# A change to a kernel

A Trainium2 kernel in raw Bass. Each change is traced through the code before it is run; then its result is given, and at the end why.

## The inputs

From the reference program:

~~~python
kernel_name = 'mk_xattn_ffn_d2_seqx_r8_b74d92'
~~~

The reference program's inputs, by name, type and shape:

~~~text
x: float32 [8, 128, 128]
ctx_1024: float32 [8, 128, 128]
L0_xattn_Wq1: float32 [128, 512]
L0_xattn_Wk1: float32 [128, 512]
L0_xattn_Wv1: float32 [128, 512]
L0_xattn_Wq2: float32 [128, 512]
L0_xattn_Wk2: float32 [128, 512]
L0_xattn_Wv2: float32 [128, 512]
L0_xattn_alpha_attn: float32 []
L0_xattn_Wout: float32 [512, 128]
L0_xattn_bout: float32 [128]
L0_ffn_Wg: float32 [128, 8]
L0_ffn_We: float32 [128, 128]
L0_ffn_be: float32 [128]
L1_xattn_Wq: float32 [128, 512]
L1_xattn_Wk: float32 [128, 512]
L1_xattn_Wv: float32 [128, 512]
L1_xattn_Wo: float32 [512, 128]
L1_xattn_bo: float32 [128]
L1_ffn_router_w: float32 [8, 128]
L1_ffn_W1: float32 [8, 128, 512]
L1_ffn_b1: float32 [8, 512]
L1_ffn_W2: float32 [8, 512, 128]
L1_ffn_b2: float32 [8, 128]
~~~

## The kernel

This version passes the check below. Parts that the changes do not touch are left out, as marked.

~~~python
from contextlib import ExitStack
import concourse.bass as bass
from concourse import mybir
ALU = mybir.AluOpType
ACT = mybir.ActivationFunctionType
AX = mybir.AxisListType
F32 = mybir.dt.float32
BF16 = mybir.dt.bfloat16
I32 = mybir.dt.int32
U32 = mybir.dt.uint32
F16 = mybir.dt.float16
EPS = 1e-5
def two_layers(nc, x, ctx_1024, L0_xattn_Wq1, L0_xattn_Wk1, L0_xattn_Wv1, L0_xattn_Wq2, L0_xattn_Wk2,
               L0_xattn_Wv2, L0_xattn_alpha_attn, L0_xattn_Wout, L0_xattn_bout, L0_ffn_Wg, L0_ffn_We,
               L0_ffn_be, L1_xattn_Wq, L1_xattn_Wk, L1_xattn_Wv, L1_xattn_Wo, L1_xattn_bo,
               L1_ffn_router_w, L1_ffn_W1, L1_ffn_b1, L1_ffn_W2, L1_ffn_b2, out):
    NT, P, D = x.shape
    INNER = L0_xattn_Wq1.shape[1]
    DH = 64
    H = INNER // DH
    C = INNER // P
    E = L0_ffn_Wg.shape[1]
    FF = L1_ffn_W1.shape[2]
    FC = FF // P
    T = NT * P
    SCALE = float(DH) ** -0.5
    CAP0 = T // E
    CAP1 = -(-(T * 5) // (E * 4))
    REM = CAP1 - P
    GR = -(-(E - 1) * REM // P)
    ST = E - 1 + GR
    PER = P // REM
    FAR = 2048.0
    ROW = 2 * D
# ... lines 35 to 37 left out
    with ctx:
        def sb(name, shape, dt=F32):
            return ctx.enter_context(nc.sbuf_tensor(name, shape, dt))
        def sems(names):
            return [ctx.enter_context(nc.semaphore(n)) for n in names.split()]
        m0, m1, s_even, s_odd, t_even, t_odd, o_a, o_b = [
            ctx.enter_context(nc.psum_tensor(n, [P, 512], F32))
            for n in ("m0", "m1", "s_even", "s_odd", "t_even", "t_odd", "o_a", "o_b")]
        s_bank, t_bank = (s_even, s_odd), (t_even, t_odd)
        def chunks(bank):
            return bank[:, :].rearrange("p (c n) -> p c n", c=C)
        ident = sb("ident", [P, P])
        ones = sb("ones", [P, P], BF16)
        before = sb("before", [P, P], BF16)
# ... lines 52 to 57 left out
        token = sb("token", [P, 2, NT])
        b20_x = sb("b20_x", [P, NT, D])
        wq1, wk1, wv1, wq2, wk2, wv2, wq, wk, wv = [
            sb(n, [D, INNER]) for n in "wq1 wk1 wv1 wq2 wk2 wv2 wq wk wv".split()]
        wout = sb("wout", [P, C, D])
        wo = sb("wo", [P, C, D])
        we_wg = sb("we_wg", [D, D + E])
        rw_rows = sb("rw_rows", [E, D])
        rw_t = sb("rw_t", [D, E])
        w1 = sb("w1", [D, E, FF])
        w2 = sb("w2", [P, E, FC, D])
        b1_rows = sb("b1_rows", [E * FC, P])
        b1_t = sb("b1_t", [P, E * FC])
        b2_rows = sb("b2_rows", [E, D])
        b2_t = sb("b2_t", [D, E])
        bout_b, be_b, bo_b, b20_b = [sb(n, [P, D]) for n in "bout_b be_b bo_b b20_b".split()]
        alpha = sb("alpha", [P, 4])
        x_in = sb("x_in", [P, D])
        ctx_in = sb("ctx_in", [P, D])
        stat_n, mv_n, rstd_n = sb("stat_n", [P, 6]), sb("mv_n", [P, 2]), sb("rstd_n", [P, 2])
        xn = sb("xn", [P, D])
        xc_t = sb("xc_t", [D, 2, P])
        xb = sb("xb", [P, D])
        q1, k1, q2, k2 = [sb(n, [P, C, P]) for n in "q1 k1 q2 k2".split()]
        v1, v2 = [sb(n, [P, H, DH]) for n in "v1 v2".split()]
        probs = sb("probs", [P, 2, C, P])
        probs_t = sb("probs_t", [P, 2, C, P])
        low = sb("low", [P, 2, C])
        wsum = sb("wsum", [P, 2, C])
        rsum = sb("rsum", [P, 2, C])
        att_at = sb("att_at", [P, C, P])
# ... lines 89 to 122 left out
        s_idx = sb("s_idx", [P, ST], U32)
        prob_row = sb("prob_row", [P, T])
        ahead = sb("ahead", [P, NT, T], BF16)
        ties = sb("ties", [P, NT, P], BF16)
        hid0 = sb("hid0", [P, FC, T])
        acc = sb("acc", [P, NT, D])
        xg = sb("xg", [P, ST, ROW])
        xg_t = sb("xg_t", [D, E - 1, CAP1])
        hid = sb("hid", [P, 2, FC, CAP1])
        y_t = sb("y_t", [D, E - 1, P])
        y_last = sb("y_last", [D, E - 1, REM])
        y_rows = sb("y_rows", [P, ST, D])
        rows_dram = nc.dram_tensor("rows_dram", [T, ROW], F32, kind="Internal").ap()
        x_in_s, ctx_in_s, alpha_in, wq2_in, wk1_in, wv1_in, wq1_in, wk2_in, wv2_in, wv_in = sems(
            "x_in_s ctx_in_s alpha_in wq2_in wk1_in wv1_in wq1_in wk2_in wv2_in wv_in")
        bout_in, small_in, late_a_in, stage_b_in, w1_in, w2_in = sems(
            "bout_in small_in late_a_in stage_b_in w1_in w2_in")
        const_s, alpha_exp, alpha_s, rw_mm, small_s = sems(
            "const_s alpha_exp alpha_s rw_mm small_s")
        n_mv, n_rstd, n_xn, n_mm, n_sb, xb_s = sems(
            "n_mv n_rstd n_xn n_mm n_sb xb_s")
        q2_mm, q2_sb, k1_mm, k1_sb, v1_mm, v1_sb, q1_mm, q1_sb, k2_mm, k2_sb, v2_mm, v2_sb = sems(
            "q2_mm q2_sb k1_mm k1_sb v1_mm v1_sb q1_mm q1_sb k2_mm k2_sb v2_mm v2_sb")
        kl_mm, kl_sb, vl_mm, vl_sb, vl_moved = sems("kl_mm kl_sb vl_mm vl_sb vl_moved")
        d1_mm, d2_mm, dl_mm, d1_low, d2_low, dl_low, d1_exp, d2_exp, dl_exp = sems(
            "d1_mm d2_mm dl_mm d1_low d2_low dl_low d1_exp d2_exp dl_exp")
        d1_rec, d2_rec, dl_rec, d1_w, d2_w, dl_w = sems("d1_rec d2_rec dl_rec d1_w d2_w dl_w")
        d1_tmm, d2_tmm, dl_tmm = sems("d1_tmm d2_tmm dl_tmm")
        d1_tsb = sems("d1_tsb_even d1_tsb_odd")
        d2_tsb = sems("d2_tsb_even d2_tsb_odd")
        dl_tsb = sems("dl_tsb_even dl_tsb_odd")
        oa_mm, oa_sb, x1_mm, x1_s = sems("oa_mm oa_sb x1_mm x1_s")
        def half(n, par):
            return 2 * n - 1 + par
        def both(n):
            return 2 * n
# ... lines 159 to 171 left out
        hid0_mm, hid0_sb, y0_mm, b20_x_s, acc_s, acc_out, xgt_mm, xgt_sb = sems(
            "hid0_mm hid0_sb y0_mm b20_x_s acc_s acc_out xgt_mm xgt_sb")
        xg_in = sems("xg0_in xg1_in xg2_in xg3_in xg4_in xg5_in xg6_in xg7_in xg8_in")
        hid_mm, hid_sb_act, hid_sb_dve, yt_mm, yt_sb, yr_mm, yr_sb, out_s = sems(
            "hid_mm hid_sb_act hid_sb_dve yt_mm yt_sb yr_mm yr_sb out_s")
        block = ctx.enter_context(nc.Block())
        def before_d1(k, c, d2_s, dl_s):
            return (dl_s, k - 1) if c else (d2_s, k)
# ... lines 180 to 182 left out
        GATHER_FOR = [[0, 7], [1], [2], [3], [4, 8], [5], [6]]
        GATHERS = [j for js in GATHER_FOR for j in js]
        ROWS_OF = {1: [0], 2: [1], 3: [2], 4: [3, 7], 5: [4], 6: [5], 7: [6, 8]}
        ROWS = [j for e in range(1, E) for j in ROWS_OF[e]]
        def rows_used(j):
            return (E - 1 - PER) * REM if j == E else P
        def experts_of(j):
            e0 = PER * (j - (E - 1))
            return slice(e0, min(e0 + PER, E - 1))
        @block.sync
        def _(sp):
            sp.dma_start(x_in[:, :], x[0]).then_inc(x_in_s, 16)
            sp.dma_start(wq2[:, :], L0_xattn_Wq2).then_inc(wq2_in, 16)
            sp.dma_start(wk1[:, :], L0_xattn_Wk1).then_inc(wk1_in, 16)
            sp.dma_start(wv1[:, :], L0_xattn_Wv1).then_inc(wv1_in, 16)
            sp.dma_start(wq1[:, :], L0_xattn_Wq1).then_inc(wq1_in, 16)
            sp.dma_start(wk2[:, :], L0_xattn_Wk2).then_inc(wk2_in, 16)
            sp.dma_start(wv[:, :], L1_xattn_Wv).then_inc(wv_in, 16)
            sp.dma_start(wv2[:, :], L0_xattn_Wv2).then_inc(wv2_in, 16)
            sp.dma_start(wk[:, :], L1_xattn_Wk).then_inc(late_a_in, 16)
            sp.dma_start(wout[:, :, :], L0_xattn_Wout.rearrange("(c p) n -> p c n", p=P)).then_inc(late_a_in, 16)
            sp.dma_start(be_b[:, :], L0_ffn_be.rearrange("(a d) -> a d", a=1).broadcast_to([P, D])).then_inc(stage_b_in, 16)
            sp.dma_start(we_wg[:, 0:D], L0_ffn_We).then_inc(stage_b_in, 16)
            sp.dma_start(we_wg[:, D:D + E], L0_ffn_Wg).then_inc(stage_b_in, 16)
            sp.dma_start(bo_b[:, :], L1_xattn_bo.rearrange("(a d) -> a d", a=1).broadcast_to([P, D])).then_inc(stage_b_in, 16)
            sp.dma_start(wq[:, :], L1_xattn_Wq).then_inc(stage_b_in, 16)
            sp.dma_start(wo[:, :, :], L1_xattn_Wo.rearrange("(c p) n -> p c n", p=P)).then_inc(stage_b_in, 16)
            sp.dma_start(b20_b[:, :], L1_ffn_b2[0:1, :].broadcast_to([P, D])).then_inc(w2_in, 16)
            w1_d = L1_ffn_W1.rearrange("e p f -> p e f")
            w2_d = L1_ffn_W2.rearrange("e (c p) n -> p e c n", p=P)
            sp.dma_start(w1[:, 0, :], w1_d[:, 0, :]).then_inc(w1_in, 16)
            sp.dma_start(w2[:, 0, :, :], w2_d[:, 0, :, :]).then_inc(w2_in, 16)
            rows_to = rows_dram.rearrange("(t p) d -> p t d", p=P)
            def next_tile(n):
                sp.wait_ge(n_xn, n)
                sp.wait_ge(xb_s, n)
                sp.dma_start(x_in[:, :], x[bass.ds(n, 1)].rearrange("a p d -> (a p) d")).then_inc(x_in_s, 16)
                sp.wait_ge(n_mm, n)
                sp.dma_start(ctx_in[:, :], ctx_1024[bass.ds(n, 1)].rearrange("a p d -> (a p) d")).then_inc(ctx_in_s, 16)
                sp.dma_start(w1[:, bass.ds(n, 1), :].rearrange("p a f -> p (a f)"),
                             w1_d[:, bass.ds(n, 1), :].rearrange("p a f -> p (a f)")).then_inc(w1_in, 16)
                sp.dma_start(w2[:, bass.ds(n, 1), :, :].rearrange("p a c n -> p (a c) n"),
                             w2_d[:, bass.ds(n, 1), :, :].rearrange("p a c n -> p (a c) n")).then_inc(w2_in, 16)
            next_tile(1)
            next_tile(2)
            with sp.Fori(3, NT) as n:
                next_tile(n)
                sp.wait_ge(x3_all_s, n - 2)
                sp.wait_ge(h_all_s, n - 2)
                sp.dma_start(rows_to[:, bass.ds(n - 3, 1), :].rearrange("p a d -> p (a d)"),
                             rows_all[:, bass.ds(n - 3, 1), :].rearrange("p a d -> p (a d)")).then_inc(rows_stored, 16)
            sp.wait_ge(x3_all_s, NT - 2)
            sp.wait_ge(h_all_s, NT - 2)
            sp.dma_start(rows_to[:, NT - 3, :], rows_all[:, NT - 3, :]).then_inc(rows_stored, 16)
            sp.wait_ge(c_h, NT - 1)
            sp.dma_start(rows_to[:, NT - 2, :], rows_all[:, NT - 2, :]).then_inc(rows_stored, 16)
            sp.wait_ge(c_h, NT)
            sp.dma_start(rows_to[:, NT - 1, :], rows_all[:, NT - 1, :]).then_inc(rows_stored, 16)
            for g in range(2):
                sp.wait_ge(acc_s, g + 1)
                sp.dma_start(out.rearrange("t p d -> p t d")[:, 4 * g:4 * g + 4, :],
                             acc[:, 4 * g:4 * g + 4, :]).then_inc(acc_out, 16)
            sp.wait_ge(acc_out, 32)
        @block.gpsimd
        def _(pool):
            nc.gpsimd.memset(ident[:, :], 0.0).then_inc(const_s, 1)
            nc.gpsimd.memset(ones[:, :], 1.0).then_inc(const_s, 1)
            nc.gpsimd.memset(minus_half[:, :], -0.5).then_inc(const_s, 1)
            nc.gpsimd.memset(eps_col[:, :], EPS).then_inc(const_s, 1)
            pool.wait_ge(const_s, 4)
            nc.gpsimd.affine_select(out=ident[:, :], in_=ident[:, :], compare_op=ALU.not_equal, fill=1.0, base=0,
                                    pattern=[[-1, P]], channel_multiplier=1).then_inc(const_s, 1)
            def rstd(mv, r, mv_s, r_s, n):
                pool.wait_ge(mv_s, both(n))
                nc.gpsimd.tensor_tensor(r[:, 0:1], mv[:, 1:2], eps_col[:, :], ALU.add).then_inc(r_s, 1)
                pool.wait_ge(r_s, both(n) - 1)
                nc.gpsimd.tensor_tensor(r[:, 1:2], r[:, 0:1], minus_half[:, :], ALU.pow).then_inc(r_s, 1)
            def residual(k):
                pool.wait_ge(x_in_s, 16 * (k + 1))
                nc.gpsimd.tensor_tensor(xb[:, :], x_in[:, :], bout_b[:, :], ALU.add).then_inc(xb_s, 1)
            rstd(mv_n, rstd_n, n_mv, n_rstd, 1)
            pool.dma_start(alpha[:, 0:1], L0_xattn_alpha_attn.rearrange("(a b) -> a b", a=1).broadcast_to([P, 1])).then_inc(alpha_in, 16)
            nc.gpsimd.affine_select(out=before[:, :], in_=ones[:, :], compare_op=ALU.is_gt, fill=0.0, base=0,
                                    pattern=[[1, P]], channel_multiplier=-1).then_inc(const_s, 1)
            nc.gpsimd.memset(pick_sum[:, :], 0.0).then_inc(const_s, 1)
            for e in range(E):
                nc.gpsimd.memset(first_first[:, e:e + 1], float(E - e)).then_inc(const_s, 1)
            pool.wait_ge(bout_in, 16)
            residual(0)
            def count_choice(n):
                pool.wait_ge(loc_mm, n)
                nc.gpsimd.tensor_tensor(pick_sum[:, :], pick_sum[:, :], pick[:, :], ALU.add).then_inc(pick_sum_s, 1)
            def x2_and_bias(n, c):
                pool.wait_ge(x2_s, n)
                if c:
                    pool.wait_ge(x3_s, n - 1)
                nc.gpsimd.tensor_tensor(xb2[:, :], x2[:, :], bo_b[:, :], ALU.add).then_inc(xb2_s, 1)
            def move_vl(n, c):
                pool.wait_ge(vl_sb, n)
                if c:
                    pool.wait_ge(ob_mm, n - 1)
                nc.gpsimd.tensor_tensor(pool_carrier[:, :], eps_col[:, :], eps_col[:, :], ALU.add)
                nc.gpsimd.tensor_copy(vl[:, :, :], vl_next[:, :, :]).then_inc(vl_moved, 1)
            def step(k, b, c, nxt):
                nA, nB, nC = k + 1, k, k - 1
# ... lines 288 to 296 left out
                if c:
                    pool.wait_ge(x3_s, nC)
                    nc.gpsimd.tensor_copy(rows_all[:, bass.ds(k - 2, 1), D:2 * D].rearrange("p a d -> p (a d)"),
                                          x3[:, :]).then_inc(x3_all_s, 1)
                if b:
                    move_vl(nB, c)
                if c:
                    pool.wait_ge(c_h, nC)
                    nc.gpsimd.tensor_copy(rows_all[:, bass.ds(k - 2, 1), 0:D].rearrange("p a d -> p (a d)"),
                                          h_c[:, :]).then_inc(h_all_s, 1)
                    pool.wait_ge(ct_sb, nC)
                    nc.gpsimd.tensor_copy(ht_all[:, bass.ts(k - 2, P)], h_ct[:, :]).then_inc(ht_all_s, 1)
                rstd(mv_b, rstd_b, b_mv, b_rstd, nA)
                if nxt:
                    pool.wait_ge(x1_s, nA)
                    residual(k + 1)
            step(0, False, False, True)
# ... lines 314 to 317 left out
            nc.gpsimd.iota(ranks_of[:, :], [[1, CAP1]], base=0, channel_multiplier=0,
                           allow_small_or_imprecise_dtypes=True).then_inc(const_s, 1)
            nc.gpsimd.memset(pick_id[:, :, :, :], 0.0).then_inc(const_s, 1)
            pool.wait_ge(stage_b_in, 96)
            step(1, True, False, True)
            with pool.Fori(2, NT - 1) as k:
# ... lines 324 to 328 left out
            x2_and_bias(NT, True)
            pool.wait_ge(w2_in, 16 * (NT + 1))
            pool.wait_ge(x3_all_s, NT - 2)
            for t in range(NT - 1):
                nc.gpsimd.tensor_tensor(b20_x[:, t, :], rows_all[:, t, D:2 * D], b20_b[:, :], ALU.add).then_inc(b20_x_s, 1)
            rstd(mv_c, rstd_c, c_mv, c_rstd, NT)
            pool.wait_ge(x3_s, NT)
            nc.gpsimd.tensor_tensor(b20_x[:, NT - 1, :], rows_all[:, NT - 1, D:2 * D], b20_b[:, :], ALU.add).then_inc(b20_x_s, 1)
            pool.wait_ge(rows_stored, 16 * NT)
            pool.wait_ge(g_idx_s, 1)
            for j in GATHERS:
                nc.gpsimd.indirect_dma_start(
                    out=xg[:, j, :], out_offset=None,
                    in_=rows_dram, in_offset=bass.IndirectOffsetOnAxis(ap=g_idx[:, j:j + 1], axis=0),
                    bounds_check=T - 1, oob_is_err=False).then_inc(xg_in[j], 16)
            pool.wait_ge(acc_out, 32)
            pool.wait_ge(s_idx_s, 1)
            for i, j in enumerate(ROWS):
                w = rows_used(j)
                pool.wait_ge(yr_sb, i + 1)
                nc.gpsimd.indirect_dma_start(
                    out=out.rearrange("t p d -> (t p) d"),
                    out_offset=bass.IndirectOffsetOnAxis(ap=s_idx[0:w, j:j + 1], axis=0),
                    in_=y_rows[0:w, j, :], in_offset=None, bounds_check=T - 1, oob_is_err=False).then_inc(out_s, 16)
            pool.wait_ge(out_s, 16 * ST)
        @block.scalar
        def _(act):
            act.dma_start(ctx_in[:, :], ctx_1024[0]).then_inc(ctx_in_s, 16)
            act.dma_start(bout_b[:, :], L0_xattn_bout.rearrange("(a d) -> a d", a=1).broadcast_to([P, D])).then_inc(bout_in, 16)
            act.dma_start(rw_rows[:, :], L1_ffn_router_w).then_inc(small_in, 16)
            act.dma_start(b1_rows[:, :], L1_ffn_b1.rearrange("e (c p) -> (e c) p", p=P)).then_inc(small_in, 16)
            act.dma_start(b2_rows[:, :], L1_ffn_b2).then_inc(small_in, 16)
            def out_of_psum(dst, src, mm, done, n):
                act.wait_ge(mm, n)
                nc.scalar.copy(dst, src).then_inc(done, 1)
            def queries(dst, src, mm, done, n):
                act.wait_ge(mm, n)
                nc.scalar.activation(dst, src, ACT.Copy, scale=-SCALE).then_inc(done, 1)
            def exp_half(par, low_s, tmm_before, n_before, done, n):
                act.wait_ge(low_s, half(n, par))
                if not (isinstance(n_before, int) and n_before == 0):
                    act.wait_ge(tmm_before, half(n_before, par))
                for c in range(C):
                    last = nc.scalar.activation(probs[:, par, c, :], chunks(s_bank[par])[:, c, :], ACT.Exp,
                                                bias=low[:, par, c:c + 1], scale=-1.0, accum_out=wsum[:, par, c:c + 1])
                last.then_inc(done, 1)
            def turned(par, tmm, tsb, n):
                act.wait_ge(tmm, half(n, par))
                nc.scalar.copy(probs_t[:, par, :, :], chunks(t_bank[par])).then_inc(tsb[par], 1)
            def by_head(bank):
                return bank[:, :].rearrange("p (h d) -> p h d", h=H)
            act.wait_ge(alpha_in, 16)
            nc.scalar.activation(alpha[:, 1:2], alpha[:, 0:1], ACT.Exp, scale=-1.0).then_inc(alpha_exp, 1)
            def gate_exp(n):
                act.wait_ge(g_less, n)
                nc.scalar.activation(lg[:, 1, :], lg[:, 0, :], ACT.Exp, accum_out=gate[:, 1:2]).then_inc(g_exp, 1)
# ... lines 385 to 427 left out
            def hidden0(u):
                c, t0, t1, bank = HID0[u]
                w = (t1 - t0) * P
                at = c * P if bank is m1 and t0 == NT - 1 else 0
                act.wait_ge(hid0_mm, u + 1 if t0 < NT - 1 else len(HID0))
                nc.scalar.activation(hid0[:, c, t0 * P:t1 * P], bank[:, at:at + w], ACT.Relu,
                                     bias=b1_t[:, c:c + 1]).then_inc(hid0_sb, 1)
# ... lines 435 to 465 left out
            def gathered(g):
                act.wait_ge(xgt_mm, g + 1)
                for i, j in enumerate(GATHER_FOR[g]):
                    src = t_odd[:, i * P:i * P + rows_used(j)]
                    if j < E - 1:
                        last = nc.scalar.copy(xg_t[:, j, 0:P], src)
                    else:
                        last = nc.scalar.copy(xg_t[:, experts_of(j), P:CAP1], src.rearrange("p (e r) -> p e r", r=REM))
                last.then_inc(xgt_sb, 1)
            def hidden(e):
                act.wait_ge(hid_mm, 2 * (e - 1) + 1)
                for c in range(2):
                    last = nc.scalar.activation(hid[:, e % 2, c, :], (m0, s_even)[e % 2][:, c * CAP1:(c + 1) * CAP1],
                                                ACT.Relu, bias=b1_t[:, e * FC + c:e * FC + c + 1])
                last.then_inc(hid_sb_act, 1)
            def expert_out(e):
                act.wait_ge(yt_mm, e)
                nc.scalar.activation(y_t[:, e - 1, :], t_even[:, 0:P], ACT.Identity, bias=b2_t[:, e:e + 1])
                nc.scalar.activation(y_last[:, e - 1, :], t_even[:, P:CAP1], ACT.Identity,
                                     bias=b2_t[:, e:e + 1]).then_inc(yt_sb, 1)
            gathered(0)
            for e in range(1, E):
                hidden(e)
                if e < E - 1:
                    gathered(e)
                if e > 1:
                    expert_out(e - 1)
            expert_out(E - 1)
        @block.vector
        def _(dve):
            V = nc.vector
            def stats(src, stat, mv, mv_s, n):
                V.bn_stats(stat[:, :], src).then_inc(mv_s, 1)
                dve.wait_ge(mv_s, both(n) - 1)
                V.tensor_copy(carrier[:, :], stat[:, 0:1])
                V.bn_aggr(mv[:, :], stat[:, :]).then_inc(mv_s, 1)
            def normed(dst, src, mv, r, r_s, done, n):
                dve.wait_ge(r_s, both(n))
                V.tensor_scalar(dst, src, mv[:, 0:1], r[:, 1:2], ALU.subtract, ALU.mult).then_inc(done, 1)
            def copy(dst, src, mm, done, n):
                dve.wait_ge(mm, n)
                V.tensor_copy(dst, src).then_inc(done, 1)
            def lowest(mm, low_s, exp_before, n_before, n):
                dve.wait_ge(mm, n)
                for par in range(2):
                    if not (isinstance(n_before, int) and n_before == 0):
                        dve.wait_ge(exp_before, half(n_before, par))
                    V.tensor_reduce(low[:, par, :], chunks(s_bank[par]), AX.X, ALU.min).then_inc(low_s, 1)
            def divide(par, exp_s, rec, done, n, by):
                dve.wait_ge(exp_s, half(n, par))
                V.reciprocal(rsum[:, par, :], wsum[:, par, :]).then_inc(rec, 1)
                dve.wait_ge(rec, half(n, par))
                V.scalar_tensor_tensor(out=probs[:, par, :, :], in0=probs[:, par, :, :], scalar=by,
                                       in1=rsum[:, par, :].unsqueeze(2).broadcast_to([P, C, P]),
                                       op0=ALU.mult, op1=ALU.mult).then_inc(done, 1)
# ... lines 521 to 524 left out
            dve.wait_ge(alpha_exp, 1)
            V.tensor_scalar(alpha[:, 1:2], alpha[:, 1:2], 1.0, None, ALU.add).then_inc(alpha_s, 1)
            dve.wait_ge(alpha_s, 1)
            V.reciprocal(alpha[:, 2:3], alpha[:, 1:2]).then_inc(alpha_s, 1)
            dve.wait_ge(alpha_s, 2)
            V.tensor_scalar(alpha[:, 3:4], alpha[:, 2:3], -1.0, 1.0, ALU.mult, ALU.add).then_inc(alpha_s, 1)
            copy(k1[:, :, :], chunks(m1), k1_mm, k1_sb, 1)
            dve.wait_ge(rw_mm, 1)
            V.tensor_copy(rw_t[:, :], o_a[:, 0:E]).then_inc(small_s, 1)
            V.tensor_copy(b1_t[:, :], o_a[:, 64:64 + E * FC]).then_inc(small_s, 1)
            V.tensor_copy(b2_t[:, :], o_a[:, 128:128 + E]).then_inc(small_s, 1)
            def turned_odd(tmm, tsb, n):
                dve.wait_ge(tmm, both(n))
                V.tensor_copy(probs_t[:, 1, :, :], chunks(t_odd)).then_inc(tsb[1], 1)
            def by_head(bank):
                return bank[:, :].rearrange("p (h d) -> p h d", h=H)
            def gate_choice(n, y):
                dve.wait_ge(y_mm, n)
                V.tensor_reduce(gate[:, 0:1], y[:, D:D + E], AX.X, ALU.max).then_inc(g_max, 1)
                dve.wait_ge(g_max, n)
                V.tensor_scalar(lg[:, 0, :], y[:, D:D + E], gate[:, 0:1], None, ALU.subtract).then_inc(g_less, 1)
                V.tensor_tensor(ybe[:, :], y[:, 0:D], be_b[:, :], ALU.add).then_inc(y_s, 1)
                dve.wait_ge(g_less, n)
                V.scalar_tensor_tensor(out=lg[:, 2, :], in0=lg[:, 0, :], scalar=0.0, in1=first_first[:, :],
# ... lines 549 to 552 left out
                dve.wait_ge(pick_sum_s, n - 1)
                V.tensor_scalar(pick[:, :], lg[:, 2, :], gate[:, 3:4], None, ALU.is_equal).then_inc(g_pick, 1)
            def gate_result(n, earlier):
                dve.wait_ge(g_exp, n)
# ... lines 557 to 566 left out
                V.scalar_tensor_tensor(out=x2[:, :], in0=ybe[:, :], scalar=gate[:, 5:6], in1=x1[:, :],
                                       op0=ALU.mult, op1=ALU.add).then_inc(x2_s, 1)
                dve.wait_ge(x2_s, n)
                stats(x2[:, :], stat_2, mv_2, b2_mv, n)
            def step(k, b, c, nxt):
# ... lines 572 to 593 left out
                if c:
                    dve.wait_ge(x3_mm, nC)
                    dve.wait_ge(xb2_s, nC)
                    V.tensor_tensor(x3[:, :], m0[:, 0:D], xb2[:, :], ALU.add).then_inc(x3_s, 1)
                    dve.wait_ge(x3_s, nC)
                    stats(x3[:, :], stat_c, mv_c, c_mv, nC)
# ... lines 600 to 635 left out
            step(NT - 1, True, True, False)
            def per_tile(w, t0, t1):
                return w[:, t0:t1].unsqueeze(2).broadcast_to([P, t1 - t0, E])
            def per_expert(w, t0, t1):
                return w[:, :].unsqueeze(1).broadcast_to([P, t1 - t0, E])
            chain = [0]
            def done(ins, meanwhile=None, t=None):
                chain[0] += 1
                ins.then_inc(f_dve, 1)
                if t is not None:
                    meanwhile(t)
                dve.wait_ge(f_dve, chain[0])
            def probabilities(r, t0, t1, rank=None):
                dve.wait_ge(cl_s, t1)
                done(V.tensor_reduce(r_max[:, t0:t1], lg_all[:, t0:t1, :], AX.X, ALU.max))
                V.tensor_tensor(r_less[:, t0:t1, :], lg_all[:, t0:t1, :], per_tile(r_max, t0, t1), ALU.subtract).then_inc(f_less, 1)
                if rank is not None:
                    before_earlier(rank)
                dve.wait_ge(f_exp, r)
                done(V.tensor_reduce(r_sum[:, t0:t1], r_exp[:, t0:t1, :], AX.X, ALU.add))
                V.reciprocal(r_prob[:, t0:t1], r_sum[:, t0:t1]).then_inc(f_prob, 1)
            def choices(r, t0, t1, rank=None):
                dve.wait_ge(f_less, r)
                done(V.tensor_scalar(r_tmp[:, t0:t1, :], r_less[:, t0:t1, :], 0.0, None, ALU.is_ge), before_later, rank)
                done(V.tensor_tensor(r_mark[:, t0:t1, :], r_tmp[:, t0:t1, :], per_expert(first_first, t0, t1), ALU.mult), tied, rank)
                done(V.tensor_reduce(r_first[:, t0:t1], r_mark[:, t0:t1, :], AX.X, ALU.max))
                V.tensor_tensor(r_pick[:, t0:t1, :], r_mark[:, t0:t1, :], per_tile(r_first, t0, t1), ALU.is_equal).then_inc(f_pick, 1)
                dve.wait_ge(f_pick, r)
                for w in range(2):
                    V.tensor_tensor(pick_id[:, t0:t1, w, 0:E - 1], r_pick[:, t0:t1, 1:E],
                                    token[:, w, t0:t1].unsqueeze(2).broadcast_to([P, t1 - t0, E - 1]),
                                    ALU.mult).then_inc(pick_id_s, 1)
            def before_earlier(t):
                w = (t + 1) * P
                V.tensor_scalar(ahead[:, t, 0:w], prob_row[:, 0:w], r_prob[:, t:t + 1], None, ALU.is_lt)
            def before_later(t):
                if t < NT - 2:
                    w = (t + 1) * P
                    V.tensor_scalar(ahead[:, t, w:T - P], prob_row[:, w:T - P], r_prob[:, t:t + 1], None, ALU.is_le)
            def tied(t):
                V.scalar_tensor_tensor(out=ties[:, t, :], in0=prob_row[:, t * P:(t + 1) * P], scalar=r_prob[:, t:t + 1],
                                       in1=before[:, :], op0=ALU.is_equal, op1=ALU.mult).then_inc(ahead_s, 1)
            def ranks_before(t):
                before_earlier(t)
                before_later(t)
                tied(t)
# ... lines 682 to 685 left out
            dve.wait_ge(xb2_s, NT - 1)
            V.tensor_tensor(rows_all[:, NT - 2, D:2 * D], m0[:, 0:D], xb2[:, :], ALU.add).then_inc(x3_s, 1)
            normed(h_2[:, :], x2[:, :], mv_2, rstd_2, b2_rstd, b2_h, NT)
            dve.wait_ge(x3_s, NT - 1)
# ... lines 690 to 704 left out
            dve.wait_ge(xb2_s, NT)
            V.tensor_tensor(rows_all[:, NT - 1, D:2 * D], m0[:, 0:D], xb2[:, :], ALU.add).then_inc(x3_s, 1)
            dve.wait_ge(x3_s, NT)
            stats(rows_all[:, NT - 1, D:2 * D], stat_c, mv_c, c_mv, NT)
# ... lines 709 to 718 left out
            V.tensor_tensor(ahead[:, 0:NT - 1, T - P:T], prob_row[:, T - P:T].unsqueeze(1).broadcast_to([P, NT - 1, P]),
                            r_prob[:, 0:NT - 1].unsqueeze(2).broadcast_to([P, NT - 1, P]), ALU.is_le).then_inc(ahead_s, 1)
            dve.wait_ge(rank_mm, 1)
            done(V.tensor_tensor(r_tmp[:, :, :], o_a[:, 0:NT * E].rearrange("p (t e) -> p t e", t=NT),
                                 r_pick[:, :, :], ALU.mult))
            done(V.tensor_reduce(r_pos[:, :], r_tmp[:, :, :], AX.X, ALU.add))
            for t in range(NT):
                V.tensor_scalar(at_rank[:, t, :], ranks_of[:, :], r_pos[:, t:t + 1], None, ALU.is_equal).then_inc(at_rank_s, 1)
            dve.wait_ge(idx_mm, 1)
            V.tensor_copy(g_idx[:, :], o_b[:, 0:ST]).then_inc(g_idx_s, 1)
            V.tensor_scalar(s_idx[:, :], o_b[:, ST:2 * ST], FAR, None, ALU.add).then_inc(s_idx_s, 1)
            dve.wait_ge(b20_x_s, NT)
            for g in range(2):
                dve.wait_ge(y0_mm, g + 1)
                V.tensor_tensor(acc[:, 4 * g:4 * g + 4, :], chunks((s_even, s_odd)[g]), b20_x[:, 4 * g:4 * g + 4, :],
                                ALU.add).then_inc(acc_s, 1)
            def hidden(e):
                dve.wait_ge(hid_mm, 2 * (e - 1) + 2)
                for c in range(2):
                    last = V.tensor_scalar(hid[:, e % 2, 2 + c, :], (m1, s_odd)[e % 2][:, c * CAP1:(c + 1) * CAP1],
                                           b1_t[:, e * FC + 2 + c:e * FC + 3 + c], 0.0, ALU.add, ALU.max)
                last.then_inc(hid_sb_dve, 1)
            def rows_out(e):
                for j in ROWS_OF[e]:
                    i, w = ROWS.index(j), rows_used(j)
                    dve.wait_ge(yr_mm, i + 1)
                    V.tensor_tensor(y_rows[0:w, j, :], (o_a, o_b)[i % 2][0:w, 0:D], xg[0:w, j, D:2 * D],
                                    ALU.add).then_inc(yr_sb, 1)
            for e in range(1, E):
                hidden(e)
                if e > 2:
                    rows_out(e - 2)
            rows_out(E - 2)
            rows_out(E - 1)
        @block.tensor
        def _(pe):
            mm = nc.tensor.matmul
            turn = nc.tensor.transpose
            xn_t, c_t = xc_t[:, 0, :], xc_t[:, 1, :]
            def project(bank, w, src, done):
                for c in range(C):
                    last = mm(chunks(bank)[:, c, :], w[:, c * P:(c + 1) * P], src, start=True, stop=True)
                last.then_inc(done, 1)
            def project_rows(bank, w, src, done):
                mm(bank[:, :], src, w[:, :], start=True, stop=True).then_inc(done, 1)
            def scores(q, kk, done):
                for c in range(C):
                    for par in range(2):
                        rows = slice(par * DH, (par + 1) * DH)
                        last = mm(chunks(s_bank[par])[:, c, :], q[rows, c, :], kk[rows, c, :], start=True, stop=True)
                last.then_inc(done, 1)
            def turn_half(par, w, done, n):
                pe.wait_ge(w, half(n, par))
                for c in range(C):
                    last = turn(chunks(t_bank[par])[:, c, :], probs[:, par, c, :], ident[:, :])
                last.then_inc(done, 1)
            def turn_probs(w, copied_before, n_before, done, n):
                for par in range(2):
                    if copied_before is not None:
                        pe.wait_ge(copied_before[par], n_before)
                    turn_half(par, w, done, n)
            def weigh(bank, v, copied, n, fresh, done):
                for par in range(2):
                    pe.wait_ge(copied[par], n)
                for c in range(C):
                    for par in range(2):
                        last = mm(chunks(bank)[par * DH:(par + 1) * DH, c, :], v[:, 2 * c + par, :], probs_t[:, par, c, :],
                                  start=(fresh and c == 0), stop=(done is not None), skip_group_check=True)
                if done is not None:
                    last.then_inc(done, 1)
            def both_copied(tsb, n):
                pe.wait_ge(tsb[0], n)
                pe.wait_ge(tsb[1], n)
            def join_heads(bank, att_t, w, done):
                for c in range(C):
                    last = mm(bank[:, 0:D], att_t[:, c, :], w[:, c, :], start=(c == 0), stop=(c == C - 1))
                last.then_inc(done, 1)
            def turn_next(n):
                pe.wait_ge(ctx_in_s, 16 * n)
                turn(chunks(t_odd)[:, 1, :], ctx_in[:, :], ident[:, :])
                pe.wait_ge(n_xn, n)
                turn(chunks(t_odd)[:, 0, :], xn[:, :], ident[:, :]).then_inc(n_mm, 1)
            def keep_awake(bank, times):
                for _ in range(times):
                    mm(bank[:, :], ones[:, :], ones[:, :].unsqueeze(1).broadcast_to([P, 4, P]), start=True, stop=True)
# ... lines 804 to 807 left out
            def loaded(k, at, s, n=16):
                if isinstance(k, int) and k == at:
                    pe.wait_ge(s, n)
            def step(k, b, c, nxt):
# ... lines 812 to 822 left out
                if b:
                    pe.wait_ge(b_h, nB)
                    turn(o_b[:, 0:P], h_b[:, :], ident[:, :]).then_inc(bt_mm, 1)
                loaded(k, 0, wq1_in)
                project(m1, wq1, xn_t, q1_mm)
                if b:
                    loaded(k, 1, stage_b_in, 96)
                    pe.wait_ge(bt_sb, nB)
                    mm(o_b[:, P:P + D + E], h_bt[:, :], we_wg[:, :], start=True, stop=True).then_inc(y_mm, 1)
                    pe.wait_ge(x1_s, nB)
                loaded(k, 0, wk2_in)
# ... lines 834 to 858 left out
                if b:
                    pe.wait_ge(b2_h, nB)
                    turn(o_b[:, 3 * P:4 * P], h_2[:, :], ident[:, :]).then_inc(b2t_mm, 1)
                loaded(k, 0, wv2_in)
                pe.wait_ge(v1_sb, nA)
# ... lines 864 to 909 left out
            def first_projections(k):
                pe.wait_ge(n_sb, k + 1)
                loaded(k, 0, wq2_in)
                project(m0, wq2, c_t, q2_mm)
                loaded(k, 0, wk1_in)
                if not (isinstance(k, int) and k == 0):
                    pe.wait_ge(kl_sb, k)
                project(m1, wk1, xn_t, k1_mm)
            def count_choices(n, out=o_a[:, 0:E]):
                pe.wait_ge(g_pick, n)
                mm(out, before[:, :], pick[:, :], start=True, stop=False)
                pe.wait_ge(pick_sum_s, n - 1)
                mm(out, ones[:, :], pick_sum[:, :], start=False, stop=True).then_inc(loc_mm, 1)
# ... lines 923 to 933 left out
            def hidden0(u):
                c, t0, t1, bank = HID0[u]
                w = (t1 - t0) * P
                at = c * P if bank is m1 and t0 == NT - 1 else 0
                mm(bank[:, at:at + w], w1[:, 0, c * P:(c + 1) * P], ht_all[:, t0 * P:t1 * P],
                   start=True, stop=True).then_inc(hid0_mm, 1)
            def probability_row(bank, t0, t1):
                for t in range(t0, t1):
                    last = turn(chunks(bank)[:, t - t0, :], r_prob[:, t:t + 1].broadcast_to([P, P]), ident[:, :])
                last.then_inc(row_mm, 1)
            def ranks(t, n, start=False, stop=False):
                return mm(o_a[:, n * E:(n + 1) * E], ahead[:, t, n * P:(n + 1) * P], r_pick[:, t, :],
                          start=start, stop=stop, skip_group_check=True)
            def tied(t, stop=False):
                return mm(o_a[:, t * E:(t + 1) * E], ties[:, t, :], r_pick[:, t, :],
                          start=False, stop=stop, skip_group_check=True)
            def out0(t, bank, done=None):
                for c in range(FC):
                    last = mm(chunks(bank)[:, t % 4, :], hid0[:, c, t * P:(t + 1) * P], w2[:, 0, c, :],
                              start=(c == 0), stop=(c == FC - 1))
                if done is not None:
                    last.then_inc(done, 1)
            pe.wait_ge(d2_tsb[0], NT)
            turn_half(0, dl_w, dl_tmm, NT - 1)
            pe.wait_ge(w1_in, 16 * NT)
            pe.wait_ge(ht_all_s, NT - 2)
            pe.wait_ge(kl_sb, NT)
# ... lines 961 to 964 left out
            pe.wait_ge(dl_tsb[0], NT - 1)
            turn(t_even[:, 0:P], h_b[:, :], ident[:, :]).then_inc(bt_mm, 1)
            pe.wait_ge(d2_tsb[1], NT)
            turn_half(1, dl_w, dl_tmm, NT - 1)
            pe.wait_ge(bt_sb, NT)
            pe.wait_ge(oa_sb, NT)
            mm(o_a[:, 0:D + E], h_bt[:, :], we_wg[:, :], start=True, stop=True).then_inc(y_mm, 1)
            pe.wait_ge(vl_moved, NT - 1)
            weigh(o_b, vl, dl_tsb, NT - 1, True, ob_mm)
# ... lines 974 to 979 left out
            pe.wait_ge(b2_h, NT)
            turn(t_even[:, 0:P], h_2[:, :], ident[:, :]).then_inc(b2t_mm, 1)
            pe.wait_ge(b2t_sb, NT)
            pe.wait_ge(x3_s, NT - 1)
            project(m0, wq, h_2t[:, :], ql_mm)
            pe.wait_ge(c_h, NT - 1)
            pe.wait_ge(dl_tsb[1], NT - 1)
            turn(t_odd[:, 0:P], rows_all[:, NT - 2, 0:D], ident[:, :]).then_inc(ct_mm, 1)
            pe.wait_ge(ct_sb, NT - 1)
            mm(t_even[:, 0:E], ht_all[:, (NT - 2) * P:(NT - 1) * P], rw_t[:, :], start=True, stop=True).then_inc(cl_mm, 1)
            pe.wait_ge(ql_sb, NT)
            pe.wait_ge(kl_sb, NT)
# ... lines 992 to 1010 left out
            weigh(o_b, vl, dl_tsb, NT, True, ob_mm)
            pe.wait_ge(w2_in, 16 * (NT + 1))
            pe.wait_ge(hid0_sb, 6)
            out0(0, s_even)
# ... lines 1015 to 1017 left out
            def ranks_of_tile(t):
                pe.wait_ge(ahead_s, t + 1)
                for n in range(NT - 1):
                    ranks(t, n, start=(t == 0 and n == 0))
                tied(t)
# ... lines 1023 to 1027 left out
            both_copied(dl_tsb, NT)
            turn(t_even[:, 0:P], rows_all[:, NT - 1, 0:D], ident[:, :]).then_inc(ct_mm, 1)
            pe.wait_ge(ct_sb, NT)
            mm(t_odd[:, 0:E], ht_all[:, (NT - 1) * P:T], rw_t[:, :], start=True, stop=True).then_inc(cl_mm, 1)
            ranks_of_tile(3)
            pe.wait_ge(f_prob, 2)
            probability_row(t_even, NT - 1, NT)
            pe.wait_ge(hid0_sb, 8)
            for u in range(8, 12):
                hidden0(u)
            for t in range(4, NT - 1):
                ranks_of_tile(t)
            pe.wait_ge(f_pick, 2)
            pe.wait_ge(ahead_s, NT)
            for n in range(NT):
                ranks(NT - 1, n)
            tied(NT - 1)
            pe.wait_ge(ahead_s, NT + 1)
            for t in range(NT - 1):
                last = ranks(t, NT - 1, stop=(t == NT - 2))
            last.then_inc(rank_mm, 1)
            pe.wait_ge(hid0_sb, 12)
            out0(2, s_even)
            out0(3, s_even, y0_mm)
            ids = o_b[:, 0:2 * ST].rearrange("p (w j) -> p w j", w=2)
            pe.wait_ge(const_s, 11 + E)
            pe.wait_ge(pick_id_s, 4)
            for t in range(NT):
                pe.wait_ge(at_rank_s, t + 1)
                mm(ids[:, :, 0:E - 1], at_rank[:, t, 0:P], pick_id[:, t, :, 0:E - 1],
                   start=(t == 0), stop=(t == NT - 1), skip_group_check=True)
            for t in range(NT):
                for k in range(PER):
                    last = mm(ids[k * REM:(k + 1) * REM, :, E - 1:ST], at_rank[:, t, P:CAP1],
                              pick_id[:, t, :, :].rearrange("p w (g k) -> p w g k", g=GR)[:, :, :, k],
                              start=False, stop=(t == NT - 1), skip_group_check=True)
            last.then_inc(idx_mm, 1)
            for t in range(4, NT):
                out0(t, s_odd, y0_mm if t == NT - 1 else None)
            pe.wait_ge(row_sb, 3)
            pe.wait_ge(cl_s, NT)
            keep_awake(t_even, 6)
            def gathered(g):
                if g:
                    pe.wait_ge(xgt_sb, g)
                for i, j in enumerate(GATHER_FOR[g]):
                    pe.wait_ge(xg_in[j], 16)
                    w = rows_used(j)
                    last = turn(t_odd[:, i * P:i * P + w], xg[0:w, j, 0:D], ident[0:w, 0:w])
                last.then_inc(xgt_mm, 1)
            def hidden(e):
                pe.wait_ge(xgt_sb, e)
                for g in range(2):
                    if g == 1 and e > 2:
                        rows(e - 2)
                    if e > 2:
                        pe.wait_ge((hid_sb_act, hid_sb_dve)[g], e - 2)
                    bank = ((m0, m1), (s_even, s_odd))[e % 2][g]
                    for c in range(2):
                        f = 2 * g + c
                        last = mm(bank[:, c * CAP1:(c + 1) * CAP1], w1[:, e, f * P:(f + 1) * P],
                                  xg_t[:, e - 1, :], start=True, stop=True)
                    last.then_inc(hid_mm, 1)
            def expert_out(e, between=None):
                pe.wait_ge(hid_sb_act, e)
                pe.wait_ge(hid_sb_dve, e)
                if e > 1:
                    pe.wait_ge(yt_sb, e - 1)
                for c in range(FC):
                    if c == 2 and between is not None:
                        between()
                    last = mm(t_even[:, 0:CAP1], w2[:, e, c, :], hid[:, e % 2, c, :],
                              start=(c == 0), stop=(c == FC - 1))
                last.then_inc(yt_mm, 1)
            def rows(e):
                for j in ROWS_OF[e]:
                    i, w = ROWS.index(j), rows_used(j)
                    pe.wait_ge(yt_sb, e)
                    if i >= 2:
                        pe.wait_ge(yr_sb, i - 1)
                    src = y_t[:, j, :] if j < E - 1 else y_last[:, experts_of(j), :].rearrange("p e r -> p (e r)")
                    turn((o_a, o_b)[i % 2][0:w, 0:D], src, ident[:, :]).then_inc(yr_mm, 1)
            gathered(0)
            pe.wait_ge(acc_s, 2)
            pe.wait_ge(s_idx_s, 1)
            hidden(1)
            gathered(1)
            for e in range(2, E):
                hidden(e)
                if e < E - 1:
                    gathered(e)
                expert_out(e - 1)
            expert_out(E - 1, between=lambda: rows(E - 2))
            rows(E - 1)
_INS = ['x', 'ctx_1024', 'L0_xattn_Wq1', 'L0_xattn_Wk1', 'L0_xattn_Wv1', 'L0_xattn_Wq2', 'L0_xattn_Wk2', 'L0_xattn_Wv2',
        'L0_xattn_alpha_attn', 'L0_xattn_Wout', 'L0_xattn_bout', 'L0_ffn_Wg', 'L0_ffn_We', 'L0_ffn_be', 'L1_xattn_Wq',
        'L1_xattn_Wk', 'L1_xattn_Wv', 'L1_xattn_Wo', 'L1_xattn_bo', 'L1_ffn_router_w', 'L1_ffn_W1', 'L1_ffn_b1',
        'L1_ffn_W2', 'L1_ffn_b2']
_OUTS = [((8, 128, 128), 'float32')]
def kernel(**inputs):
    import numpy as _np
    import concourse.bacc as _bacc
    from concourse import mybir as _mybir
    from concourse.bass_utils import run_bass_kernel_spmd as _run
    nc = _bacc.Bacc("TRN2", target_bir_lowering=False, num_devices=1)
    arrays, args = {}, []
    for name in _INS:
        a = _np.ascontiguousarray(inputs[name])
        if a.ndim == 0:
            a = a.reshape(1)
        arrays[f"in_{name}_dram"] = a
        args.append(nc.dram_tensor(f"in_{name}_dram", a.shape, _mybir.dt.from_np(a.dtype), kind="ExternalInput").ap())
    for i, (shape, dtype) in enumerate(_OUTS):
        dt = _mybir.dt.from_np(_np.dtype(dtype))
        args.append(nc.dram_tensor(f"out_{i}_dram", shape, dt, kind="ExternalOutput").ap())
# ... lines 1143 to 1147 left out
~~~

## The check

Each version is built for the chip and then run in the instruction-level simulator with its race detector on. The run must end, and the outputs must be finite and agree with the reference within bounds. A version can fail by a data race, a semaphore race, a deadlock, NaN or inf, wrong values, a read of memory that it has not written, or a refusal by the build. The simulator fills memory that was never written with NaN and refuses most reads of bytes that still belong to an earlier tile.

## Change 1, to the kernel above

~~~diff
--- before.py
+++ after.py
@@ -70,7 +70,7 @@
         b1_t = sb("b1_t", [P, E * FC])
         b2_rows = sb("b2_rows", [E, D])
         b2_t = sb("b2_t", [D, E])
-        bout_b, be_b, bo_b, b20_b = [sb(n, [P, D]) for n in "bout_b be_b bo_b b20_b".split()]
+        bout_b, be_b, bo_b, b20_b, b27_b = [sb(n, [P, D]) for n in "bout_b be_b bo_b b20_b b27_b".split()]
         alpha = sb("alpha", [P, 4])
         x_in = sb("x_in", [P, D])
         ctx_in = sb("ctx_in", [P, D])
@@ -135,8 +135,8 @@
         rows_dram = nc.dram_tensor("rows_dram", [T, ROW], F32, kind="Internal").ap()
         x_in_s, ctx_in_s, alpha_in, wq2_in, wk1_in, wv1_in, wq1_in, wk2_in, wv2_in, wv_in = sems(
             "x_in_s ctx_in_s alpha_in wq2_in wk1_in wv1_in wq1_in wk2_in wv2_in wv_in")
-        bout_in, small_in, late_a_in, stage_b_in, w1_in, w2_in = sems(
-            "bout_in small_in late_a_in stage_b_in w1_in w2_in")
+        bout_in, small_in, late_a_in, stage_b_in, w1_in, w2_in, b27_in, b27_x_s = sems(
+            "bout_in small_in late_a_in stage_b_in w1_in w2_in b27_in b27_x_s")
         const_s, alpha_exp, alpha_s, rw_mm, small_s = sems(
             "const_s alpha_exp alpha_s rw_mm small_s")
         n_mv, n_rstd, n_xn, n_mm, n_sb, xb_s = sems(
@@ -208,6 +208,7 @@
             sp.dma_start(wq[:, :], L1_xattn_Wq).then_inc(stage_b_in, 16)
             sp.dma_start(wo[:, :, :], L1_xattn_Wo.rearrange("(c p) n -> p c n", p=P)).then_inc(stage_b_in, 16)
             sp.dma_start(b20_b[:, :], L1_ffn_b2[0:1, :].broadcast_to([P, D])).then_inc(w2_in, 16)
+            sp.dma_start(b27_b[:, :], L1_ffn_b2[E - 1:E, :].broadcast_to([P, D])).then_inc(b27_in, 16)
             w1_d = L1_ffn_W1.rearrange("e p f -> p e f")
             w2_d = L1_ffn_W2.rearrange("e (c p) n -> p e c n", p=P)
             sp.dma_start(w1[:, 0, :], w1_d[:, 0, :]).then_inc(w1_in, 16)
@@ -345,6 +346,13 @@
             pool.wait_ge(s_idx_s, 1)
             for i, j in enumerate(ROWS):
                 w = rows_used(j)
+                if i == 4:
+                    pool.wait_ge(b27_in, 16)
+                    for jb, r0 in ((E - 2, 0), (E, (E - 2 - PER) * REM)):
+                        pool.wait_ge(xg_in[jb], 16)
+                        r1 = rows_used(jb)
+                        nc.gpsimd.tensor_tensor(xg[r0:r1, jb, D:2 * D], xg[r0:r1, jb, D:2 * D], b27_b[r0:r1, :],
+                                                ALU.add).then_inc(b27_x_s, 1)
                 pool.wait_ge(yr_sb, i + 1)
                 nc.gpsimd.indirect_dma_start(
                     out=out.rearrange("t p d -> (t p) d"),
@@ -490,7 +498,6 @@
                     gathered(e)
                 if e > 1:
                     expert_out(e - 1)
-            expert_out(E - 1)
         @block.vector
         def _(dve):
             V = nc.vector
@@ -742,13 +749,14 @@
                 for j in ROWS_OF[e]:
                     i, w = ROWS.index(j), rows_used(j)
                     dve.wait_ge(yr_mm, i + 1)
-                    V.tensor_tensor(y_rows[0:w, j, :], (o_a, o_b)[i % 2][0:w, 0:D], xg[0:w, j, D:2 * D],
-                                    ALU.add).then_inc(yr_sb, 1)
+                    bank = m0 if j == E - 2 else o_b if j == E else (o_a, o_b)[i % 2]
+                    V.tensor_tensor(y_rows[0:w, j, :], bank[0:w, 0:D], xg[0:w, j, D:2 * D], ALU.add).then_inc(yr_sb, 1)
             for e in range(1, E):
                 hidden(e)
                 if e > 2:
                     rows_out(e - 2)
             rows_out(E - 2)
+            dve.wait_ge(b27_x_s, 2)
             rows_out(E - 1)
         @block.tensor
         def _(pe):
@@ -1048,7 +1056,6 @@
             last.then_inc(rank_mm, 1)
             pe.wait_ge(hid0_sb, 12)
             out0(2, s_even)
-            out0(3, s_even, y0_mm)
             ids = o_b[:, 0:2 * ST].rearrange("p (w j) -> p w j", w=2)
             pe.wait_ge(const_s, 11 + E)
             pe.wait_ge(pick_id_s, 4)
@@ -1062,6 +1069,7 @@
                               pick_id[:, t, :, :].rearrange("p w (g k) -> p w g k", g=GR)[:, :, :, k],
                               start=False, stop=(t == NT - 1), skip_group_check=True)
             last.then_inc(idx_mm, 1)
+            out0(3, s_even, y0_mm)
             for t in range(4, NT):
                 out0(t, s_odd, y0_mm if t == NT - 1 else None)
             pe.wait_ge(row_sb, 3)
@@ -1078,8 +1086,6 @@
             def hidden(e):
                 pe.wait_ge(xgt_sb, e)
                 for g in range(2):
-                    if g == 1 and e > 2:
-                        rows(e - 2)
                     if e > 2:
                         pe.wait_ge((hid_sb_act, hid_sb_dve)[g], e - 2)
                     bank = ((m0, m1), (s_even, s_odd))[e % 2][g]
@@ -1088,14 +1094,12 @@
                         last = mm(bank[:, c * CAP1:(c + 1) * CAP1], w1[:, e, f * P:(f + 1) * P],
                                   xg_t[:, e - 1, :], start=True, stop=True)
                     last.then_inc(hid_mm, 1)
-            def expert_out(e, between=None):
+            def expert_out(e):
                 pe.wait_ge(hid_sb_act, e)
                 pe.wait_ge(hid_sb_dve, e)
                 if e > 1:
                     pe.wait_ge(yt_sb, e - 1)
                 for c in range(FC):
-                    if c == 2 and between is not None:
-                        between()
                     last = mm(t_even[:, 0:CAP1], w2[:, e, c, :], hid[:, e % 2, c, :],
                               start=(c == 0), stop=(c == FC - 1))
                 last.then_inc(yt_mm, 1)
@@ -1114,11 +1118,26 @@
             gathered(1)
             for e in range(2, E):
                 hidden(e)
+                if e > 2:
+                    rows(e - 2)
                 if e < E - 1:
                     gathered(e)
                 expert_out(e - 1)
-            expert_out(E - 1, between=lambda: rows(E - 2))
-            rows(E - 1)
+            pe.wait_ge(hid_sb_act, E - 1)
+            pe.wait_ge(hid_sb_dve, E - 1)
+            def last_rows(out, t0, t1, c):
+                return mm(out, hid[:, (E - 1) % 2, c, t0:t1], w2[:, E - 1, c, :], start=(c == 0), stop=(c == FC - 1))
+            for c in range(FC):
+                if c == 2:
+                    rows(E - 2)
+                last = last_rows(m0[:, 0:D], 0, P, c)
+            last.then_inc(yr_mm, 1)
+            others = (E - 2 - PER) * REM
+            pe.wait_ge(yr_sb, ROWS.index(E) - 1)
+            turn(o_b[0:others, 0:D], y_last[:, PER:E - 2, :].rearrange("p e r -> p (e r)"), ident[:, :])
+            for c in range(FC):
+                last = last_rows(o_b[others:others + REM, 0:D], P, CAP1, c)
+            last.then_inc(yr_mm, 1)
 _INS = ['x', 'ctx_1024', 'L0_xattn_Wq1', 'L0_xattn_Wk1', 'L0_xattn_Wv1', 'L0_xattn_Wq2', 'L0_xattn_Wk2', 'L0_xattn_Wv2',
         'L0_xattn_alpha_attn', 'L0_xattn_Wout', 'L0_xattn_bout', 'L0_ffn_Wg', 'L0_ffn_We', 'L0_ffn_be', 'L1_xattn_Wq',
         'L1_xattn_Wk', 'L1_xattn_Wv', 'L1_xattn_Wo', 'L1_xattn_bo', 'L1_ffn_router_w', 'L1_ffn_W1', 'L1_ffn_b1',
~~~

### Trace

1. The diff in order.
 - A new SBUF tile `b27_b` [P, D] fp32, and semaphores `b27_in`, `b27_x_s`.
 - SP: one DMA of `L1_ffn_b2[E - 1:E, :]`, broadcast, into `b27_b`.
 - Pool: at `i == 4` of the scatter loop, two in-place adds on `xg[.., jb, D:2 * D]`.
 - Scalar: the final `expert_out(E - 1)` goes.
 - Vector: `rows_out` picks `m0` for j = E-2 and `o_b` for j = E, with a wait `b27_x_s` ≥ 2 before `rows_out(E - 1)`.
 - Tensor: `out0(3, s_even, y0_mm)` moves behind the `ids` matmuls; `rows(e - 2)` moves from inside `hidden` to after it; the last expert computes its rows directly into `m0` and `o_b[64:96]`.

2. Constants. The output shape gives NT = 8, P = D = 128, T = 1024. The tables match E = 8: CAP1 = 160, REM = 32, GR = 2, ST = 9, PER = 4. FC = 4 fits `HID0` and `hid0_sb` 12. ROWS = [0,1,2,3,7,4,5,6,8]; `rows_used(8)` = 96, all others 128. `experts_of(7)` = 0:4 and `experts_of(8)` = 4:7. Expert 7 therefore owns j = 6 and rows 64..95 of j = 8.

3. Is `b27_b` filled before it is read? Its only reader is Pool, behind `pool.wait_ge(b27_in, 16)`, and one DMA raises that semaphore. It has its own name, so the count `w2_in` ≥ 144 (b20 plus eight w2 slices) keeps its meaning. The tile adds 512 bytes per partition. Some allocations are left out, so no total can be formed.

4. Pool adds: are they legal, and on the right rows? The pairs are (6, 0) and (8, (8-2-4)*32 = 64). The first covers rows 0..127, the second 64..95. All operands are in SBUF and start at the same partition within each instruction. Each Q7 core touches its own partitions, and neither add reads what the other writes, so the Trainium skill's warning about consecutive Pool instructions is not met. The gather is covered by `pool.wait_ge(xg_in[jb], 16)`. PE reads only `xg[0:w, j, 0:D]`, other bytes. The Vector engine reads the altered bytes only in `rows_out(7)`, behind `dve.wait_ge(b27_x_s, 2)`.

5. Can that wait form a cycle? Pool reaches i = 4 after `yr_sb` ≥ 4. The Vector engine supplies 4 in `rows_out(4)`, with j = 3, before it stops at `b27_x_s`. Pool then adds twice and waits for 5. `acc_out` and `s_idx_s` are also raised before the expert loop on Vector. No cycle.

6. The moved `out0(3, s_even, y0_mm)`. Its operand was secured by `hid0_sb` ≥ 12, and `out0(2, s_even)` comes before it. Its start clears bits in `s_even`, but the groups of tiles 0..2 are finished, and clearing bits leaves data. `y0_mm` still reads 1 after tile 3 and 2 after tile 7. Vector first waits `idx_mm`, now raised earlier, then `y0_mm` 1. The next writer of `s_even`, `hidden(1)`, is behind `pe.wait_ge(acc_s, 2)`. Closed.

7. The moved `rows(e - 2)`. At e = 3 PE runs both halves of `hidden(3)`, then `rows(1)` waits `yt_sb` ≥ 1. Scalar raised that in its e = 2 trip, from `yt_mm` 1, posted by `expert_out(1)` in PE's e = 2 trip. Vector's `hidden(3)` needs `hid_mm` 6, now posted before `rows(1)`, and `rows_out(1)` follows. At e = 6, `rows(4)` issues i = 3 (`yr_sb` ≥ 2) and i = 4 (`yr_sb` ≥ 3); both come from `rows_out(3)` or earlier. At e = 7, `rows(5)` has i = 5 and needs `yr_sb` 4, from `rows_out(4)`. None wait on later work.

8. Removed Scalar call. Scalar's last `expert_out` is 6, raising `yt_sb` to 6; PE's largest demand is `yt_sb` ≥ 6 in `rows(6)`. `yt_mm` ends at 6. `y_t[:, 6, :]` and `y_last[:, 6, :]` stay unwritten. Are they read? `rows(7)` is gone, and the new transpose reads `y_last[:, PER:E - 2, :]` = 4:6, written by experts 5 and 6. Nothing reads index 6.

9. `m0`: free when the last expert begins? `hidden(6)` wrote `m0` and Scalar read it; PE waits `hid_sb_act` ≥ 7, and Scalar is strict FIFO, so that read is over. `hid_sb_act` ≥ 7 and `hid_sb_dve` ≥ 7 also cover all four chunks of `hid[:, 1]`. The product `hid[:, 1, c, 0:128].T @ w2[:, 7, c, :]` is tokens × D, contraction over f within a chunk, the right orientation. The bias comes from `b27_b`.

10. Count of `yr_mm`. After `rows(5)` it is 6. At c = 2 `rows(6)` turns j = 5 into `o_a` (i = 6, `yr_sb` ≥ 5, `yt_sb` ≥ 6): 7. The open group is in `m0`, another bank, so its bits are untouched. The fourth `m0` matmul gives 8, which `rows_out` uses for j = 6, i = 7, with `bank = m0`. The final matmul gives 9 for j = 8, i = 8, with `o_b`. Numbers and banks agree. For i = 6 the choice `(o_a, o_b)[0]` matches PE.

11. `o_b` at the end. Its last reader is i = 5, j = 4, done at `yr_sb` 6. PE waits `ROWS.index(E) - 1` = 7, which is stronger. Does 7 deadlock? It comes from `rows_out(6)`, which precedes the wait on `b27_x_s`. Good. The transpose writes partitions 0..63 (64 source columns). The matmuls write `o_b[64:96, 0:128]` from `hid[:, 1, c, 128:160]`, 32 columns. Start partition 64 is an allowed column tile. By the Trainium skill's PSUM page, `first_mm` clears bits only in the quadrants written, here 64..95, and no data. The transposed rows survive.

12. Does `yr_mm` 9 cover the transpose too? Matmuls complete in program order per the Trainium skill's TensorE page, so the final increment covers both. Vector reads `m0` for j = 6 while PE may write `o_b`: separate banks. `o_b[0:96]` is fully written by rows 0..63 and 64..95.

13. Values. Row group j = 8: rows 0..31 and 32..63 are experts 5 and 6, with bias through `y_last`; rows 64..95 get the bias through `xg`. Each bias is added once. j = 6 likewise.

14. The scatter loop is otherwise unchanged: `yr_sb` ≥ i + 1 up to 9, and nine completions on `out_s`. Semaphores grow by two; the printed names are below the 256 on the core, of which some are reserved, and the left-out list cannot be counted.

15. Weighing. No fault is left open. The riskiest new access is the final write to `o_b`, transpose and direct matmuls in one bank; it is closed by `pe.wait_ge(yr_sb, ROWS.index(E) - 1)` and by the quadrant split at 64. Next is the Pool add on `xg`, closed by `dve.wait_ge(b27_x_s, 2)`. The forecast is that the version passes.

Verdict before the run: it passes the check (chance of passing: 93 in 100).

### Result

The version failed with a data race.

~~~text
RaceCondition: Serialization hazard (Pool instruction with Q7 core 4 reading SBUF partitions 64-79 then Pool instruction with Q7 core 0 reading SBUF partitions 64-79): the earlier instruction completes at semaphore $254 >= 64 and engine Pool has only waited for $254 >= 0 when the current instruction issues; two Q7 cores both reading, or both writing, the same 16 SBUF partitions at the same time can corrupt data and hang the Pool engine (seen on trn2 hardware). Make the Pool engine wait for the earlier instruction's completion before it issues the current one.
Earlier instruction:
I-399 :  PL DMACopy out=[dt.float32@out_0_dram_set:[[128, 1024], [1, 128]]] in=[dt.float32@y_rows_set+384:[[1152, 128], [1, 128]], dt.uint32@s_idx_set+3:[[9, 128], [1, 1]], R[Pool_val_1023_397]] queue=qPoolDynamic mode=Copy oob_is_err=False cce_op=AluOpType.bypass single_packet=False ant_dge_precooked=False  update:S[out_s]+=16
Current instruction:
I-404 :  PL TensorTensor wait:S[xg8_in]>=16 out=[dt.float32@xg_set+149632:[[2304, 32], [1, 128]]] in=[dt.float32@xg_set+149632:[[2304, 32], [1, 128]], dt.float32@b27_b_set+8192:[[128, 32], [1, 128]]] op=AluOpType.add  update:S[b27_x_s]++1
~~~

## Trying a fix

Q7 cores are counted from an operand's start partition. The current instruction, the `(E, (E - 2 - PER) * REM)` add, starts at 64, so core 0 takes partitions 64-79. The earlier one is the scatter with `s_idx_set+3`, j = 3, whose indices on 64-79 core 4 reads. Its completion brings `out_s` to 4 * 16 = 64; Pool has waited for none of it, and `xg8_in` speaks only for a gather. The added loop's second pair set this off; step 4 called the cores disjoint. The same slip faces the j = 6 add before it and the j = 7 scatter after it, since `yr_sb` >= 5 precedes Vector's `b27_x_s` wait. A repair that keeps this add on Pool needs matching cores, or waits or explicit drains on both sides. Moving only this add to Vector removes every misaligned pair without draining scatters; the add from partition 0 stays on Pool.

~~~diff
--- before.py
+++ after.py
@@ -349,9 +349,7 @@
                 if i == 4:
                     pool.wait_ge(b27_in, 16)
-                    for jb, r0 in ((E - 2, 0), (E, (E - 2 - PER) * REM)):
-                        pool.wait_ge(xg_in[jb], 16)
-                        r1 = rows_used(jb)
-                        nc.gpsimd.tensor_tensor(xg[r0:r1, jb, D:2 * D], xg[r0:r1, jb, D:2 * D], b27_b[r0:r1, :],
-                                                ALU.add).then_inc(b27_x_s, 1)
+                    pool.wait_ge(xg_in[E - 2], 16)
+                    nc.gpsimd.tensor_tensor(xg[:, E - 2, D:2 * D], xg[:, E - 2, D:2 * D], b27_b[:, :],
+                                            ALU.add).then_inc(b27_x_s, 1)
                 pool.wait_ge(yr_sb, i + 1)
                 nc.gpsimd.indirect_dma_start(
@@ -757,4 +755,9 @@
                     rows_out(e - 2)
             rows_out(E - 2)
+            dve.wait_ge(b27_x_s, 1)
+            dve.wait_ge(xg_in[E], 16)
+            r0, r1 = (E - 2 - PER) * REM, rows_used(E)
+            V.tensor_tensor(xg[r0:r1, E, D:2 * D], xg[r0:r1, E, D:2 * D], b27_b[r0:r1, :],
+                            ALU.add).then_inc(b27_x_s, 1)
             dve.wait_ge(b27_x_s, 2)
             rows_out(E - 1)
~~~

Pool keeps one add, from partition 0, on the same cores as the scatters' index reads. Vector's add follows `b27_x_s` >= 1, which also carries Pool's `b27_in` wait, and its result is secured by `b27_x_s` >= 2 before `rows_out(E - 1)`. The two increments are ordered, both inputs start at partition 64, and no space is added. Pool's add needs only `yr_sb` 4, so no cycle appears. A second fault in the PSUM tail, hidden by this one, is the main remaining risk. Chance of passing: 88 in 100.

The patched version passed the check.

The run confirms that the patched version passes; it was not run on a chip. The patch cures the fault, giving up one of the two Pool adds, which Vector now does just before the last expert's rows. No run tested a version with waits around a Pool add. In the forecast, "Pool's add needs only `yr_sb` 4" leaves out its waits on `b27_in` and `xg_in[E - 2]`; neither makes a cycle.

## Why change 1 failed

The deciding rule comes from the message and is real on trn2: two Q7 cores must not both read, or both write, the same 16 partitions at one time, with possible corruption or a Pool hang. The Trainium skill's GPSIMD page supports it in part: consecutive Pool instructions are no barrier between cores. Before the change no Pool compute instruction stood among the scatters, whose index operands all start at partition 0.

The trace in hindsight. Step 4 failed at "Each Q7 core touches its own partitions": it took the start-0 map for an operand beginning at partition 64. The rest of that sentence, "neither add reads what the other writes", is true but tests only a read of freshly written data. Two reads by different cores on one 16-partition group were never considered, and neither were the scatters around the adds.

The printed code showed it: `xg[r0:r1, jb, D:2 * D]` with `r0` = 64, after scatters whose only completion wait is `pool.wait_ge(out_s, 16 * ST)` after the loop. Step 15 ranked the Pool add second and closed it with a Vector wait, which does not order the add against the scatters before it. The counts in steps 5, 10 and 11 hold, and the patched version leaves the count of 2 on `b27_x_s` as it was. Step 5 misplaces `acc_out`: SP's output DMAs raise it, after Vector's `acc_s`; no cycle comes of that.

To carry over. When a change puts a Pool compute instruction near Pool instructions whose operands start at other partitions, recount which Q7 core serves each 16 partitions. Require a completion wait or an explicit drain between it and every Pool instruction, adjacent or not and DMAs issued from Pool included, where the two both read, or both write, those partitions through different cores, unless a wait already orders the two. Reads against reads count.
